# A change to a kernel

A Trainium2 kernel in Tile for eight cores. Each change is traced through the code before it is run; then its result is given, and at the end why.

## The inputs

From the reference program:

~~~python
kernel_name = 'mk_decoder_preln_d1_seqx_r8_6a9439'
~~~

The reference program's inputs, by name, type and shape, before any split over the cores:

~~~text
x: bfloat16 [4, 256, 128]
ctx_1024: bfloat16 [4, 64, 128]
L0_attn_w_qkv: bfloat16 [128, 384]
L0_attn_ln_w: bfloat16 [128]
L0_attn_w_proj: bfloat16 [128, 128]
L0_xattn_ln_gamma: bfloat16 [128]
L0_xattn_ln_beta: bfloat16 [128]
L0_xattn_w_q: bfloat16 [128, 1024]
L0_xattn_w_kv: bfloat16 [128, 2048]
L0_xattn_w_out: bfloat16 [1024, 128]
L0_xattn_b_out: bfloat16 [128]
L0_xattn_gate: bfloat16 [1]
L0_ffn_router_w: bfloat16 [16, 128]
L0_ffn_bias: bfloat16 [16]
L0_ffn_gate_w: bfloat16 [16, 128, 128]
L0_ffn_up_w: bfloat16 [16, 128, 128]
L0_ffn_down_w: bfloat16 [16, 128, 128]
L0_ffn_sh_gate_w: bfloat16 [128, 256]
L0_ffn_sh_up_w: bfloat16 [128, 256]
L0_ffn_sh_down_w: bfloat16 [256, 128]
~~~

## The kernel

This version passes the check below.

~~~python
import ml_dtypes
import numpy as np
import concourse.bass as bass
import concourse.tile as tile
from concourse import mybir
DP = ("core_a", "core_b", "hbm")
F32 = mybir.dt.float32
F32R = mybir.dt.float32r
F16 = mybir.dt.float16
BF = mybir.dt.bfloat16
I32 = mybir.dt.int32
ALU = mybir.AluOpType
ACT = mybir.ActivationFunctionType
AX = mybir.AxisListType
def input_shard_spec():
    return {
        "x": (("core_a", "core_b"), "hbm", None),
        "ctx_1024": (("core_a", "core_b"), None, None),
    }
def _consts():
    p = np.arange(128)
    mask_t = np.where((p[:, None] % 32) > np.arange(32)[None, :], -1e30, 0.0)
    mask_s = np.where(np.arange(32)[None, :] > (p[:, None] % 32), -1e30, 0.0)
    ones_bd = (p[:, None] // 32 == (np.arange(128)[None, :] // 8) % 4).astype(np.float64)
    blk2 = (p[:, None] // 64 == np.arange(2)[None, :]).astype(np.float64)
    c = np.concatenate([mask_t, mask_s, ones_bd, blk2], axis=1)
    return np.ascontiguousarray(c.astype(ml_dtypes.bfloat16))
def kernel(tc: tile.TileContext, ins: dict, outs: list) -> None:
    nc = tc.nc
    sp = nc.sync
    P = 128
    cst = nc.inline_tensor(_consts(), name="kconsts")
    low = nc.inline_tensor(
        np.ascontiguousarray(np.broadcast_to(np.r_[-2.0 - np.arange(16) * 2.0**-19, 3e38], (128, 17)).astype(np.float32)), name="klow"
    )
    with tc.sbuf_pool(name="sb", bufs=1) as sb, tc.psum_pool(name="ps", bufs=1) as ps:
        def st(shape, dt, name):
            return sb.tile(list(shape), dt, name=name)
        def bank(i, shape, dt, name):
            return ps.tile(list(shape), dt, name=name, tag="b%d" % i)
        mine = st([P, 128], BF, "mine")
        every = st([P, 8, 128], BF, "every")
        ET = mybir.EngineType
        with tc.manual_schedule(engines={ET.PE, ET.DVE, ET.Activation, ET.Pool, ET.SP}):
            _body(tc, nc, ins, st, bank, cst, low, mine)
        with tc.collective(replica_groups=[list(range(8))], shared_outs=[every[:]], sems=1) as cc:
            (recv,) = cc.sems
            cc.remote_dma_broadcast_einops(every[:], mine[:], remote_sem=recv, repeat="R (q i) f -> S (R q) i f", sizes={"i": 8})
            cc.wait_inc(recv, 16, acquire=[every[:]])
        sp.dma_start(
            out=outs[0][:, :, :].flatten_outer_dims().rearrange("(p i) f -> p i f", i=8), in_=every[:]
        )
def _body(tc, nc, ins, st, bank, cst, low, mine):
    P = 128
    pe, act, dve, pool, sp = nc.tensor, nc.scalar, nc.vector, nc.gpsimd, nc.sync
    x_sb = st([P, 128], BF, "x_sb")
    wqkv = st([P, 384], BF, "wqkv")
    ctx = st([64, 128], BF, "ctx")
    cs_t = st([P, 194], BF, "cs_t")
    lnw = st([P, 128], BF, "lnw")
    wkv = st([P, 2048], BF, "wkv")
    wq2 = st([P, 1024], BF, "wq2")
    wp = st([P, 128], BF, "wp")
    wo2 = st([P, 8, 128], BF, "wo2")
    gb = st([P, 2], BF, "gb")
    gate = st([P, 1], BF, "gate")
    bo = st([1, 128], BF, "bo")
    rw = st([16, 128], BF, "rw")
    rbias = st([P, 16], BF, "rbias")
    masked = st([P, 17], F32, "masked")
    gw = st([P, 18, 128], BF, "gw")
    uw = st([P, 18, 128], BF, "uw")
    dw = st([P, 18, 128], BF, "dw")
    sp.dma_start(out=x_sb[:], in_=ins["x"][:, :, :].flatten_outer_dims())
    act.dma_start(out=wqkv[:], in_=ins["L0_attn_w_qkv"][:, :])
    sp.dma_start(out=ctx[:], in_=ins["ctx_1024"][:, :, :].flatten_outer_dims())
    act.dma_start(out=lnw[:], in_=ins["L0_attn_ln_w"][:].unsqueeze(0).broadcast_to([P, 128]))
    sp.dma_start(out=cs_t[:], in_=cst[:, :])
    sp.dma_start(out=wkv[:], in_=ins["L0_xattn_w_kv"][:, :])
    sp.dma_start(out=wq2[:], in_=ins["L0_xattn_w_q"][:, :])
    sp.dma_start(out=wp[:], in_=ins["L0_attn_w_proj"][:, :])
    sp.dma_start(out=wo2[:], in_=ins["L0_xattn_w_out"][:, :].rearrange("(j p) n -> p j n", p=128))
    sp.dma_start(out=gw[:, 16:18, :], in_=ins["L0_ffn_sh_gate_w"][:, :].rearrange("d (s f) -> d s f", s=2))
    sp.dma_start(out=uw[:, 16:18, :], in_=ins["L0_ffn_sh_up_w"][:, :].rearrange("d (s f) -> d s f", s=2))
    sp.dma_start(out=gw[:, 0:16, :], in_=ins["L0_ffn_gate_w"][:, :, :].rearrange("e d f -> d e f"))
    sp.dma_start(out=uw[:, 0:16, :], in_=ins["L0_ffn_up_w"][:, :, :].rearrange("e d f -> d e f"))
    sp.dma_start(out=dw[:, 16:18, :], in_=ins["L0_ffn_sh_down_w"][:, :].rearrange("(s f) d -> f s d", s=2))
    sp.dma_start(out=dw[:, 0:16, :], in_=ins["L0_ffn_down_w"][:, :, :].rearrange("e f d -> f e d"))
    ident_t = st([P, 128], BF, "ident")
    id16_t = st([P, 128], F16, "id16")
    onesf = st([P, 128], BF, "onesf")
    kh = st([P, 4, 136], F16, "kh")
    kl = st([P, 4, 136], F16, "kl")
    vh = st([P, 4, 136], F16, "vh")
    vl = st([P, 4, 136], F16, "vl")
    qh = st([P, 4, 160], F16, "qh")
    ql = st([P, 4, 160], F16, "ql")
    dve.memset(onesf[:], 1.0)
    pool.affine_select(
        out=ident_t[:], in_=onesf[:], pattern=[[-1, 128]], compare_op=ALU.is_equal, fill=0.0, base=0, channel_multiplier=1
    )
    pool.tensor_copy(id16_t[:], ident_t[:])
    ident, id16, ones = ident_t[:], id16_t[:], onesf[:]
    c5 = st([P, 4], F32, "c5")
    dve.memset(c5[:, 1:2], 1e-10)
    dve.memset(c5[:, 2:3], -0.5)
    for t in (kh, qh, kl, ql, vh, vl):
        dve.memset(t[:].rearrange("p a x -> p (a x)").bitcast(F32), 0.0)
    pool.dma_start(out=gb[:, 0:1], in_=ins["L0_xattn_ln_gamma"][:].unsqueeze(1))
    pool.dma_start(out=gb[:, 1:2], in_=ins["L0_xattn_ln_beta"][:].unsqueeze(1))
    pool.dma_start(out=gate[:], in_=ins["L0_xattn_gate"][:].unsqueeze(0).broadcast_to([P, 1]))
    w2 = st([P, 128], F32, "w2")
    pool.tensor_tensor(out=w2[:], in0=lnw[:], in1=lnw[:], op=ALU.mult)
    pool.dma_start(out=bo[:], in_=ins["L0_xattn_b_out"][:].unsqueeze(0))
    pool.dma_start(out=rw[:], in_=ins["L0_ffn_router_w"][:, :])
    pool.dma_start(out=rbias[:], in_=ins["L0_ffn_bias"][:].unsqueeze(0).broadcast_to([P, 16]))
    pool.dma_start(out=masked[:], in_=low[:, :])
    mask_t = cs_t[:, 0:32]
    mask_s = cs_t[:, 32:64]
    ones_bd = cs_t[:, 64:192]
    blk2 = cs_t[:, 192:194]
    act.preload_act_table_set("natural_log_exp_and_others")
    def kview(t):
        return t[:, :, 0:128].rearrange("p a (r e) -> p a r e", e=32)[:, :, :, 0:8]
    def qview(t):
        return t[:, :, 0:32]
    def kflat(t, a):
        return t[:].rearrange("p a x -> p (a x)")[:, a * 128:(a + 1) * 128]
    x1t = bank(5, [P, 128], F32, "x1")
    x1 = x1t[:]
    fill_rhs = ones.unsqueeze(1).broadcast_to([P, 2, 128])
    wcount = [0]
    def warm(n, b):
        t = bank(b, [P, 256], F32, "warm%d" % wcount[0])
        wcount[0] += 1
        for k in range(n):
            pe.matmul(t[:], ones, fill_rhs, start=True, stop=True)
    warm(8, 7)
    xT_ps = bank(0, [P, 128], BF, "xT_ps")
    pe.transpose(xT_ps[:], x_sb[:], ident)
    xT = st([P, 128], BF, "xT")
    dve.tensor_copy(xT[:], xT_ps[:])
    pe.matmul(x1, ident, x_sb[:], start=True, stop=False, skip_group_check=True)
    warm(1, 7)
    cs_ps = bank(2, [P, 384], F32, "cs_ps")
    csb = st([P, 384], F32, "csb")
    qkv = bank(1, [P, 384], F32, "qkv")
    sl = [slice(128, 256), slice(0, 128), slice(256, 384)]
    for i in range(2):
        pe.matmul(cs_ps[:, sl[i]], ones, wqkv[:, sl[i]], start=True, stop=True)
    for i in range(3):
        pe.matmul(qkv[:, sl[i]], xT[:], wqkv[:, sl[i]], start=True, stop=True)
    cs2_ps = bank(4, [P, 128], F32, "cs2_ps")
    pe.matmul(cs2_ps[:], ones, wqkv[:, sl[2]], start=True, stop=True)
    act.copy(csb[:, sl[0]], cs_ps[:, sl[0]])
    act.copy(csb[:, sl[1]], cs_ps[:, sl[1]])
    act.copy(csb[:, sl[2]], cs2_ps[:])
    cT_ps = bank(6, [P, 64], BF, "cT_ps")
    pe.transpose(cT_ps[:], ctx[:], ident[0:64, 0:64])
    cT = st([P, 64], BF, "cT")
    ST = bank(3, [P, 512], F32, "ST")
    pe.matmul(ST[:], ident, mask_t.unsqueeze(1).broadcast_to([P, 16, 32]), start=True, stop=False)
    warm(4, 7)
    stt = st([P, 6], F32, "stt")
    mv = st([P, 2], F32, "mv")
    nmu = st([P, 1], F32, "nmu")
    epsp = st([P, 1], F32, "epsp")
    qk = st([P, 2, 128], F32, "qk")
    ss = st([P, 3], F32, "ss")
    junk = st([P, 2, 128], F32, "junk")
    dve.bn_stats(stt[:], x_sb[:])
    dve.bn_aggr(mv[:], stt[:])
    dve.tensor_scalar(out=nmu[:], in0=mv[:, 0:1], scalar1=-1.0, scalar2=None, op0=ALU.mult)
    dve.tensor_scalar(out=epsp[:], in0=mv[:, 1:2], scalar1=1e-5, scalar2=1e-6, op0=ALU.add, op1=ALU.mult)
    dve.tensor_scalar(out=ss[:, 2:3], in0=mv[:, 1:2], scalar1=1e-5, scalar2=128.0 * (1.0 - 1e-6), op0=ALU.add, op1=ALU.mult)
    dve.scalar_tensor_tensor(out=qk[:, 1, :], in0=csb[:, 128:256], scalar=nmu[:], in1=qkv[:, 128:256], op0=ALU.mult, op1=ALU.add)
    act.activation(out=junk[:, 1, :], in_=qk[:, 1, :], func=ACT.Square, accum_out=ss[:, 1:2])
    dve.scalar_tensor_tensor(out=qk[:, 0, :], in0=csb[:, 0:128], scalar=nmu[:], in1=qkv[:, 0:128], op0=ALU.mult, op1=ALU.add)
    dve.scalar_tensor_tensor(
        out=junk[:, 0, :], in0=qk[:, 0, :], scalar=1.0, in1=qk[:, 0, :], op0=ALU.mult, op1=ALU.mult, accum_out=ss[:, 0:1]
    )
    lns = st([P, 3], F32, "lns")
    rqk = st([P, 3], F32, "rqk")
    act.activation(out=lns[:], in_=ss[:], func=ACT.Ln, bias=epsp[:], scale=1.0 / 128)
    act.activation(out=rqk[:], in_=lns[:], func=ACT.Exp, scale=-0.5)
    kw = st([P, 128], F32, "kw")
    vc = st([P, 128], F32, "vc")
    dve.scalar_tensor_tensor(out=kw[:], in0=qk[:, 1, :], scalar=float(8.0**-0.5), in1=w2[:], op0=ALU.mult, op1=ALU.mult)
    dve.scalar_tensor_tensor(out=vc[:], in0=csb[:, 256:384], scalar=nmu[:], in1=qkv[:, 256:384], op0=ALU.mult, op1=ALU.add)
    kr = "p (r a d) -> p a r d"
    qr = "p (r e) -> p r e"
    kw_v = kw[:].rearrange(kr, r=4, a=4)
    vc_v = vc[:].rearrange(kr, r=4, a=4)
    q_v = qk[:, 0, :].rearrange(qr, r=4)
    dve.tensor_scalar(out=kview(kh), in0=kw_v, scalar1=rqk[:, 1:2], scalar2=None, op0=ALU.mult)
    act.activation(out=qview(qh), in_=q_v, func=ACT.Copy, scale=rqk[:, 0:1])
    kn = st([P, 128], F32, "kn")
    qn = st([P, 128], F32, "qn")
    vn = st([P, 128], F32, "vn")
    act.activation(out=qn[:], in_=qk[:, 0, :], func=ACT.Copy, scale=rqk[:, 0:1])
    dve.tensor_scalar(out=kn[:], in0=kw[:], scalar1=rqk[:, 1:2], scalar2=None, op0=ALU.mult)
    dve.tensor_tensor(out=kview(kl), in0=kn[:].rearrange(kr, r=4, a=4), in1=kview(kh), op=ALU.subtract)
    pool.tensor_tensor(out=qview(ql), in0=qn[:].rearrange(qr, r=4), in1=qview(qh), op=ALU.subtract)
    act.activation(out=kview(vh), in_=vc_v, func=ACT.Copy, scale=rqk[:, 2:3])
    def gv(t):
        return t[:].rearrange("p g (a k) -> p a g k", k=32)
    def pv(t, o):
        return t[:, o:o + 4, :].rearrange("p a (g k) -> p a g k", k=32)
    S = bank(1, [P, 512], F32, "S")
    thk_ps = bank(0, [P, 4, 128], F16, "thk_ps")
    thq_ps = bank(4, [P, 4, 128], F16, "thq_ps")
    tlk_ps = bank(2, [P, 4, 128], F16, "tlk_ps")
    kTh = st([P, 4, 128], F16, "kTh")
    qTh = st([P, 4, 128], F16, "qTh")
    kTl = st([P, 4, 128], F16, "kTl")
    qTl = st([P, 4, 128], F16, "qTl")
    pe.matmul(S[:], ident, mask_s.unsqueeze(1).broadcast_to([P, 16, 32]), start=True, stop=False)
    warm(3, 7)
    for t, src in ((thk_ps, kh), (thq_ps, qh), (tlk_ps, kl)):
        for a in range(4):
            pe.transpose(t[:, a, :], kflat(src, a), id16)
    dve.tensor_copy(cT[:], cT_ps[:])
    vbh = st([P, 4, 128], F16, "vbh")
    vbl = st([P, 4, 128], F16, "vbl")
    def vb_mm(src, dst):
        for g in range(4):
            for a in range(4):
                pe.matmul(dst[32 * a:32 * a + 32, g, :], ident[:, 32 * g:32 * g + 32], kflat(src, a), start=True, stop=True)
    vbh_ps = bank(7, [P, 4, 128], F32, "vbh_ps")
    vb_mm(vh, vbh_ps)
    tlq_ps = bank(6, [P, 4, 128], F16, "tlq_ps")
    for a in range(4):
        pe.transpose(tlq_ps[:, a, :], kflat(ql, a), id16)
    dve.tensor_copy(gv(kTh), pv(thk_ps, 0))
    dve.tensor_copy(gv(qTh), pv(thq_ps, 0))
    dve.tensor_scalar(out=vn[:], in0=vc[:], scalar1=rqk[:, 2:3], scalar2=None, op0=ALU.mult)
    pool.tensor_tensor(out=kview(vl), in0=vn[:].rearrange(kr, r=4, a=4), in1=kview(vh), op=ALU.subtract)
    act.copy(gv(kTl), pv(tlk_ps, 0))
    act.copy(gv(qTl), pv(tlq_ps, 0))
    k2_ps = bank(0, [P, 8, 64], F32, "k2_ps")
    for g in range(4):
        pe.matmul(S[:, 128 * g:128 * g + 128], qTh[:, g, :], kTh[:, g, :], start=False, stop=(g == 3))
    for g in range(4):
        pe.matmul(ST[:, 128 * g:128 * g + 128], kTh[:, g, :], qTh[:, g, :], start=False, stop=False)
    for j in range(8):
        pe.matmul(k2_ps[:, j, :], wkv[:, 128 * j:128 * j + 128], cT[:], start=True, stop=True)
    for kt, qt in ((kTl, qTh),):
        for g in range(4):
            pe.matmul(ST[:, 128 * g:128 * g + 128], kt[:, g, :], qt[:, g, :], start=False, stop=False)
    for kt, qt in ((kTh, qTl),):
        for g in range(4):
            pe.matmul(ST[:, 128 * g:128 * g + 128], kt[:, g, :], qt[:, g, :], start=False, stop=False)
    tg = st([P, 2], F32, "tg")
    bt = st([1, 128], F32R, "bt")
    one1 = st([1, 128], F32R, "one1")
    pool.tensor_copy(one1[:], onesf[0:1, :])
    nm = st([P, 16], BF, "nm")
    dve.tensor_reduce(nm[:], S[:].rearrange("p (g k) -> p g k", k=32), axis=AX.X, op=ALU.max, negate=True)
    k2 = st([P, 8, 64], F16, "k2")
    v2 = st([P, 8, 64], F16, "v2")
    act.activation(out=tg[:, 0:1], in_=gate[:], func=ACT.Exp, scale=2.0)
    act.activation(out=k2[:], in_=k2_ps[:], func=ACT.Copy, scale=0.125)
    for g in range(4):
        for a in range(4):
            i = 4 * g + a
            pe.matmul(
                ST[32 * a:32 * a + 32, 128 * g:128 * g + 128],
                nm[:, i:i + 1].broadcast_to([P, 32]),
                ident,
                start=False,
                stop=(g == 3),
            )
    vbl_ps = bank(2, [P, 4, 128], F32, "vbl_ps")
    vb_mm(vl, vbl_ps)
    v2_ps = bank(6, [P, 8, 64], F32, "v2_ps")
    for j in range(8):
        pe.matmul(v2_ps[:, j, :], wkv[:, 1024 + 128 * j:1024 + 128 * j + 128], cT[:], start=True, stop=True)
    PT = st([P, 4, 128], F16, "PT")
    act.activation(out=PT[:].rearrange("p g c -> p (g c)"), in_=ST[:], func=ACT.Exp)
    wqT_ps = bank(1, [P, 4, 128], BF, "wqT_ps")
    wqT2_ps = bank(3, [P, 4, 128], BF, "wqT2_ps")
    for j in range(4):
        pe.transpose(wqT_ps[:, j, :], wq2[:, 128 * j:128 * j + 128], ident)
    wqT = st([P, 8, 128], BF, "wqT")
    dve.tensor_copy(vbh[:], vbh_ps[:])
    dve.tensor_copy(vbl[:], vbl_ps[:])
    dve.tensor_scalar(out=tg[:, 0:1], in0=tg[:, 0:1], scalar1=1.0, scalar2=None, op0=ALU.add)
    dve.tensor_copy(wqT[:, 0:4, :], wqT_ps[:])
    dve.reciprocal(tg[:, 1:2], tg[:, 0:1])
    dve.tensor_scalar(out=tg[:, 0:1], in0=tg[:, 1:2], scalar1=-2.0, scalar2=1.0, op0=ALU.mult, op1=ALU.add)
    L_ps = bank(0, [P, 128], F32, "L_ps")
    for r in range(4):
        pe.matmul(
            L_ps[32 * r:32 * r + 32, :], ones_bd[:, 32 * r:32 * r + 32], PT[:, :, 32 * r:32 * r + 32], start=True, stop=True
        )
    rL = st([P, 128], F32, "rL")
    lnL = st([P, 128], F32, "lnL")
    act.activation(out=lnL[:], in_=L_ps[:], func=ACT.Ln)
    act.activation(out=rL[:], in_=lnL[:], func=ACT.Exp, scale=-1.0)
    act.copy(v2[:], v2_ps[:])
    yT = bank(4, [P, 128], F32, "yT")
    for g in range(4):
        for vb, first in ((vbh, True), (vbl, False)):
            for r in range(4):
                o = yT[32 * r:32 * r + 32, 32 * g:32 * g + 32]
                pe.matmul(o, vb[:, g, 32 * r:32 * r + 32], PT[:, g, 32 * r:32 * r + 32], start=first, stop=not first)
    for j in range(4):
        pe.transpose(wqT2_ps[:, j, :], wq2[:, 512 + 128 * j:640 + 128 * j], ident)
    wpr = st([P, 128], F32R, "wpr")
    pool.tensor_copy(wpr[:], wp[:])
    gbf = st([P, 2], F32, "gbf")
    pool.tensor_copy(gbf[:], gb[:])
    gs = st([P, 8], F32, "gs")
    pool.memset(gs[:, 4:8], -3e38)
    th1 = st([P, 17], F32, "th1")
    pool.memset(th1[:, 16:17], 2e-20)
    bias2 = st([P, 4, 2, 4], F32, "bias2")
    bias2v = bias2[:].rearrange("p g d e -> p g (d e)")
    for d in range(2):
        pool.tensor_scalar(
            out=bias2[:, :, d, :], in0=rbias[:].rearrange("p (g e) -> p g e", e=4), scalar1=2.0, scalar2=1.0, op0=ALU.mult, op1=ALU.add
        )
    yn = st([P, 128], F32R, "yn")
    dve.tensor_tensor(out=yn[:], in0=yT[:], in1=rL[:], op=ALU.mult)
    dve.tensor_copy(wqT[:, 4:8, :], wqT2_ps[:])
    dve.tensor_scalar(out=bt[:], in0=bo[:], scalar1=tg[0:1, 0:1], scalar2=None, op0=ALU.mult)
    G = st([P, 2, 512], F16, "G")
    U = st([P, 2, 4, 128], F16, "U")
    gps = [bank(2, [P, 8, 64], F32, "gp0"), bank(0, [P, 8, 64], F32, "gp1")]
    for j in range(8):
        for par in range(2):
            pe.matmul(
                gps[par][:, j, :], wqT[64 * par:64 * par + 64, j, :], k2[64 * par:64 * par + 64, j, :], start=True, stop=True
            )
    pe.matmul(x1, yn[:], wpr[:], start=False, stop=True, skip_group_check=True)
    act.copy(G[:, 0, :], gps[0][:].rearrange("p j k -> p (j k)"))
    act.copy(G[:, 1, :], gps[1][:].rearrange("p j k -> p (j k)"))
    def layer_stats(src, tag):
        s6 = st([P, 6], F32, "s6" + tag)
        m2 = st([P, 2], F32, "m2" + tag)
        dve.bn_stats(s6[:], src)
        dve.bn_aggr(m2[:], s6[:])
        return m2
    ups = [bank(6, [P, 4, 128], F32, "up0"), bank(7, [P, 4, 128], F32, "up1")]
    for par in range(2):
        for j in range(8):
            h2 = j % 2
            pe.matmul(
                ups[par][64 * h2:64 * h2 + 64, j // 2, :],
                v2[64 * par:64 * par + 64, j, :],
                wo2[64 * par:64 * par + 64, j, :],
                start=True,
                stop=True,
            )
    rwT_ps = bank(3, [P, 16], BF, "rwT_ps")
    pe.transpose(rwT_ps[:], rw[:], ident[0:16, 0:16])
    warm(8, 4)
    mv2 = layer_stats(x1, "b")
    ln2 = st([P, 1], F32, "ln2")
    rstd2 = st([P, 1], F32, "rstd2")
    act.activation(out=ln2[:], in_=mv2[:, 1:2], func=ACT.Ln, bias=c5[:, 1:2], scale=1.0 + 1e-5)
    act.activation(out=rstd2[:], in_=ln2[:], func=ACT.Exp, scale=-0.5)
    rwT = st([P, 16], BF, "rwT")
    act.activation(out=rwT[:], in_=rwT_ps[:], func=ACT.Copy, scale=0.5)
    act.activation(out=U[:, 0, :, :], in_=ups[0][:], func=ACT.Copy, scale=tg[:, 0:1])
    act.activation(out=U[:, 1, :, :], in_=ups[1][:], func=ACT.Copy, scale=tg[:, 0:1])
    xn2 = st([P, 128], F16, "xn2")
    dve.tensor_scalar(out=xn2[:], in0=x1, scalar1=mv2[:, 0:1], scalar2=rstd2[:], op0=ALU.subtract, op1=ALU.mult)
    xn2_ps = bank(3, [P, 128], F16, "xn2_ps")
    pe.transpose(xn2_ps[:], xn2[:], id16)
    xnT = st([P, 128], F16, "xnT")
    warm(3, 4)
    dve.tensor_scalar(out=xnT[:], in0=xn2_ps[:], scalar1=gbf[:, 0:1], scalar2=gbf[:, 1:2], op0=ALU.mult, op1=ALU.add)
    S2 = [bank(1, [P, 512], F32, "S2a"), bank(4, [P, 512], F32, "S2b")]
    ST2 = [bank(2, [P, 4, 128], F32, "ST2a"), bank(0, [P, 4, 128], F32, "ST2b")]
    for par in range(2):
        pe.matmul(S2[par][:], xnT[:], G[:, par, :], start=True, stop=True)
    for par in range(2):
        for jj in range(4):
            pe.matmul(ST2[par][:, jj, :], G[:, par, 128 * jj:128 * jj + 128], xnT[:], start=(jj == 0), stop=False)
    nm2 = st([P, 2, 8], BF, "nm2")
    PT2 = st([P, 2, 4, 128], F16, "PT2")
    rl = st([P, 16], F16, "rl")
    PN = st([P, 2, 4, 128], F16, "PN")
    l_ps = [None, None]
    rlB = [None, None]
    for par in range(2):
        dve.tensor_reduce(nm2[:, par, :], S2[par][:].rearrange("p (h k) -> p h k", k=64), axis=AX.X, op=ALU.max, negate=True)
        for j in range(8):
            h2 = j % 2
            pe.matmul(
                ST2[par][64 * h2:64 * h2 + 64, j // 2, :],
                nm2[:, par, j:j + 1].broadcast_to([P, 64]),
                ident,
                start=False,
                stop=(j >= 6),
            )
        act.activation(out=PT2[:, par, :, :], in_=ST2[par][:], func=ACT.Exp)
        if par == 0:
            pe.matmul(x1, one1[:], bt[:], start=False, stop=False, skip_group_check=True)
            rs_ps = bank(3, [P, 16], F32, "rs_ps")
            pe.matmul(rs_ps[:], ones, rwT[:], start=True, stop=True)
            nrs = st([P, 16], F32, "nrs")
            warm(2, 7)
    warm(3, 7)
    dve.tensor_scalar(out=nrs[:], in0=rs_ps[:], scalar1=-1.0, scalar2=None, op0=ALU.mult)
    act.preload_act_table_set("silu_and_others")
    def denominators_mm(par):
        l_ps[par] = bank(3 if par == 0 else 1, [P, 8], F32, "l_ps%d" % par)
        for jj in range(4):
            pe.matmul(l_ps[par][:, 2 * jj:2 * jj + 2], PT2[:, par, jj, :], blk2, start=True, stop=True)
    def recip(par):
        with nc.allow_low_precision(reason="fp16 softmax denominators"):
            dve.reciprocal(rl[:, 8 * par:8 * par + 8], l_ps[par][:])
    def spread(par):
        rlB[par] = bank(6 if par == 0 else 4, [P, 4, 128], F16, "rlB%d" % par)
        for j in range(8):
            h2 = j % 2
            pe.transpose(
                rlB[par][64 * h2:64 * h2 + 64, j // 2, :], rl[:, 8 * par + j:8 * par + j + 1].broadcast_to([P, 64]), id16
            )
    denominators_mm(0)
    recip(0)
    x1T_t = bank(2, [P, 128], F32, "x1T")
    x1T = x1T_t[:]
    pe.matmul(x1T, x_sb[:], ident, start=True, stop=False)
    pe.matmul(x1T, wpr[:], yn[:], start=False, stop=False)
    pe.matmul(x1T, bt[:], one1[:], start=False, stop=False)
    warm(1, 7)
    denominators_mm(1)
    spread(0)
    recip(1)
    dve.tensor_tensor(out=PN[:, 0, :, :], in0=rlB[0][:], in1=PT2[:, 0, :, :], op=ALU.mult)
    spread(1)
    dve.tensor_tensor(out=PN[:, 1, :, :], in0=rlB[1][:], in1=PT2[:, 1, :, :], op=ALU.mult)
    for par in range(2):
        for jj in range(4):
            last = par == 1 and jj == 3
            pe.matmul(x1, PN[:, par, jj, :], U[:, par, jj, :], start=False, stop=last, skip_group_check=True)
        for jj in range(4):
            last = par == 1 and jj == 3
            pe.matmul(x1T, U[:, par, jj, :], PN[:, par, jj, :], start=False, stop=last)
    s63 = st([P, 6], F32, "s6c")
    mv3 = st([P, 2], F32, "m2c")
    xh = st([P, 128], BF, "xh")
    xl = st([P, 128], BF, "xl")
    dve.bn_stats(s63[:], x1)
    act.copy(xh[:], x1T)
    dve.bn_aggr(mv3[:], s63[:])
    rstd3 = st([P, 1], F32, "rstd3")
    v3 = st([P, 1], F32, "v3")
    dve.tensor_scalar(out=v3[:], in0=mv3[:, 1:2], scalar1=1e-5, scalar2=None, op0=ALU.add)
    pool.tensor_tensor(out=rstd3[:], in0=v3[:], in1=c5[:, 2:3], op=ALU.pow)
    dve.tensor_tensor(out=xl[:], in0=x1T, in1=xh[:], op=ALU.subtract)
    warm(4, 7)
    lg = bank(4, [P, 16], F32, "lg")
    pe.matmul(lg[:], xh[:], rwT[:], start=True, stop=False)
    pe.matmul(lg[:], xl[:], rwT[:], start=False, stop=True)
    lgc = st([P, 16], F32, "lgc")
    dve.scalar_tensor_tensor(out=lgc[:], in0=nrs[:], scalar=mv3[:, 0:1], in1=lg[:], op0=ALU.mult, op1=ALU.add)
    th = st([P, 16], F32, "th")
    act.activation(out=th[:], in_=lgc[:], func=ACT.Tanh, scale=rstd3[:])
    hh = st([P, 128], BF, "hh")
    dve.tensor_scalar(out=hh[:], in0=x1, scalar1=mv3[:, 0:1], scalar2=rstd3[:], op0=ALU.subtract, op1=ALU.mult)
    warm(4, 7)
    hT_ps = bank(4, [P, 128], BF, "hT_ps")
    pe.transpose(hT_ps[:], hh[:], ident)
    hT = st([P, 128], BF, "hT")
    act.copy(hT[:], hT_ps[:])
    grp = [(16, 2), (0, 4), (4, 4), (8, 4), (12, 4)]
    GB = [0, 1, 2, 0, 1]
    UB = [3, 6, 7, 3, 6]
    gp_t, up_t, sg_t, a1_t, us_t, a2_t = [{} for _ in range(6)]
    def gateup(i):
        gate_mm(i)
        up_mm(i)
    def gate_mm(i):
        e0, n = grp[i]
        gp_t[i] = bank(GB[i], [P, n, 128], F32, "gps%d" % i)
        for k in range(n):
            pe.matmul(gp_t[i][:, k, :], gw[:, e0 + k, :], hT[:], start=True, stop=True)
    def up_mm(i):
        e0, n = grp[i]
        up_t[i] = bank(UB[i], [P, n, 128], F32, "ups%d" % i)
        for k in range(n):
            pe.matmul(up_t[i][:, k, :], uw[:, e0 + k, :], hT[:], start=True, stop=True)
    def silu(i):
        sg_t[i] = st([P, grp[i][1], 128], BF, "sg%d" % i)
        act.activation(out=sg_t[i][:], in_=gp_t[i][:], func=ACT.Silu)
    def up_copy(i):
        us_t[i] = st([P, grp[i][1], 128], BF, "us%d" % i)
        act.copy(us_t[i][:], up_t[i][:])
    def a1(i, eng):
        a1_t[i] = st([P, grp[i][1], 128], BF, "a1%d" % i)
        eng.tensor_tensor(out=a1_t[i][:], in0=us_t[i][:] if i in us_t else up_t[i][:], in1=sg_t[i][:], op=ALU.mult)
    gateup(0)
    silu(0)
    s2 = st([P, 4, 2, 4], F32, "s2")
    thv = th[:].rearrange("p (g e) -> p g e", e=4)
    dve.tensor_tensor(out=s2[:], in0=thv.unsqueeze(2).broadcast_to([P, 4, 2, 4]), in1=bias2[:], op=ALU.add)
    s2f = s2[:].rearrange("p g d e -> p g (d e)")
    pr = st([P, 4, 6], F32, "pr")
    dve.tensor_tensor(out=pr[:, :, 0:4], in0=s2f[:, :, 0:4], in1=s2f[:, :, 1:5], op=ALU.add)
    dve.tensor_tensor(out=pr[:, :, 4:6], in0=s2f[:, :, 0:2], in1=s2f[:, :, 2:4], op=ALU.add)
    dve.tensor_scalar(out=th1[:, 0:16], in0=th[:], scalar1=1.0, scalar2=None, op0=ALU.add)
    dve.tensor_reduce(gs[:, 0:4], pr[:], axis=AX.X, op=ALU.max)
    gateup(1)
    silu(1)
    gateup(2)
    silu(2)
    up_copy(2)
    a1(2, pool)
    t8 = st([P, 8], F32, "t8")
    dve.max(t8[:], gs[:])
    gm = st([P, 4], I32, "gm")
    dve.tensor_scalar(out=gm[:], in0=gs[:, 0:4], scalar1=t8[:, 1:2], scalar2=None, op0=ALU.is_ge)
    dve.copy_predicated(
        masked[:, 0:16].rearrange("p (g e) -> p g e", e=4), gm[:].unsqueeze(2).broadcast_to([P, 4, 4]), s2f[:, :, 0:4]
    )
    e8 = st([P, 8], F32, "e8")
    dve.max(e8[:], masked[:, 0:16])
    tw = st([P, 17], BF, "tw")
    tws = st([P, 1], F32, "tws")
    dve.scalar_tensor_tensor(out=tw[:], in0=masked[:], scalar=e8[:, 3:4], in1=th1[:], op0=ALU.is_ge, op1=ALU.mult, accum_out=tws[:])
    cB = [bank(4, [P, 8, 128], BF, "cBa"), bank(2, [P, 8, 128], BF, "cBb")]
    def spread_cw(h):
        for e in range(8):
            pe.transpose(cB[h][:, e, :], tw[:, 8 * h + e:8 * h + e + 1].broadcast_to([P, 128]), ident)
    def down(i, src, acc, first, last):
        e0, n = grp[i]
        for k in range(n):
            pe.matmul(acc, src[:, k, :], dw[:, e0 + k, :], start=first and k == 0, stop=last and k == n - 1, skip_group_check=True)
    a1(0, dve)
    a1(1, dve)
    spread_cw(0)
    gate_mm(3)
    silu(3)
    spread_cw(1)
    up_mm(3)
    gate_mm(4)
    silu(4)
    down(0, a1_t[0], x1, False, True)
    x2s = st([P, 128], F32, "x2s")
    up_mm(4)
    up_copy(4)
    act.copy(x2s[:], x1)
    routed = bank(7, [P, 128], F32, "routed")
    def a2(i):
        a2_t[i] = st([P, 4, 128], BF, "a2%d" % i)
        o = 4 * ((i - 1) % 2)
        dve.tensor_tensor(out=a2_t[i][:], in0=cB[(i - 1) // 2][:, o:o + 4, :], in1=a1_t[i][:], op=ALU.mult)
    rtw = st([P, 1], F32, "rtw")
    dve.reciprocal(rtw[:], tws[:])
    dve.tensor_scalar(out=rtw[:], in0=rtw[:], scalar1=2.5, scalar2=None, op0=ALU.mult)
    a2(1)
    a1(3, dve)
    down(1, a2_t[1], routed[:], True, False)
    a2(2)
    down(2, a2_t[2], routed[:], False, False)
    a2(3)
    down(3, a2_t[3], routed[:], False, False)
    a1(4, dve)
    a2(4)
    down(4, a2_t[4], routed[:], False, True)
    dve.scalar_tensor_tensor(out=mine[:], in0=routed[:], scalar=rtw[:], in1=x2s[:], op0=ALU.mult, op1=ALU.add)
~~~

## The check

Each version is built for the chip and then run in the instruction-level simulator with its race detector on. The run must end, and the outputs must be finite and agree with the reference within bounds. A version can fail by a data race, a semaphore race, a deadlock, NaN or inf, wrong values, a read of memory that it has not written, or a refusal by the build. The simulator fills memory that was never written with NaN and refuses most reads of bytes that still belong to an earlier tile. Tile gives a tile its slot at its first write; tiles of one tag take their slots in the order in which the code first writes them, while other ready work may be reordered; a deadlock over slots is found when the kernel is built.

## Change 1, to the kernel above

~~~diff
--- before.py
+++ after.py
@@ -39,17 +39,20 @@
         def bank(i, shape, dt, name):
             return ps.tile(list(shape), dt, name=name, tag="b%d" % i)
         mine = st([P, 128], BF, "mine")
-        every = st([P, 8, 128], BF, "every")
+        every = [st([64, 8, 128], BF, "every%d" % h) for h in range(2)]
         ET = mybir.EngineType
         with tc.manual_schedule(engines={ET.PE, ET.DVE, ET.Activation, ET.Pool, ET.SP}):
             _body(tc, nc, ins, st, bank, cst, low, mine)
-        with tc.collective(replica_groups=[list(range(8))], shared_outs=[every[:]], sems=1) as cc:
-            (recv,) = cc.sems
-            cc.remote_dma_broadcast_einops(every[:], mine[:], remote_sem=recv, repeat="R (q i) f -> S (R q) i f", sizes={"i": 8})
-            cc.wait_inc(recv, 16, acquire=[every[:]])
-        sp.dma_start(
-            out=outs[0][:, :, :].flatten_outer_dims().rearrange("(p i) f -> p i f", i=8), in_=every[:]
-        )
+        out = outs[0][:, :, :].flatten_outer_dims().rearrange("(p h i) f -> h p i f", h=2, i=8)
+        with tc.collective(replica_groups=[list(range(8))], shared_outs=[t[:] for t in every], sems=2) as cc:
+            for h in range(2):
+                cc.remote_dma_broadcast_einops(
+                    every[h][:], mine[64 * h:64 * h + 64, :], remote_sem=cc.sems[h], repeat="R (q i) f -> S (R q) i f", sizes={"i": 8}
+                )
+            for h in range(2):
+                cc.wait_inc(cc.sems[h], 16, acquire=[every[h][:]])
+        for h, eng in enumerate((nc.sync, nc.scalar)):
+            eng.dma_start(out=out[h], in_=every[h][:])
 def _body(tc, nc, ins, st, bank, cst, low, mine):
     P = 128
     pe, act, dve, pool, sp = nc.tensor, nc.scalar, nc.vector, nc.gpsimd, nc.sync
@@ -91,8 +94,9 @@
     onesf = st([P, 128], BF, "onesf")
     kh = st([P, 4, 136], F16, "kh")
     kl = st([P, 4, 136], F16, "kl")
-    vh = st([P, 4, 136], F16, "vh")
-    vl = st([P, 4, 136], F16, "vl")
+    vh = st([P, 128], F16, "vh")
+    vl = st([P, 128], F16, "vl")
+    sel = st([P, 4, 4, 32], F16, "sel")
     qh = st([P, 4, 160], F16, "qh")
     ql = st([P, 4, 160], F16, "ql")
     dve.memset(onesf[:], 1.0)
@@ -104,8 +108,9 @@
     c5 = st([P, 4], F32, "c5")
     dve.memset(c5[:, 1:2], 1e-10)
     dve.memset(c5[:, 2:3], -0.5)
-    for t in (kh, qh, kl, ql, vh, vl):
+    for t in (kh, qh, kl, ql):
         dve.memset(t[:].rearrange("p a x -> p (a x)").bitcast(F32), 0.0)
+    dve.tensor_copy(sel[:], id16_t[:].rearrange("p (g k) -> p g k", k=32).unsqueeze(2).broadcast_to([P, 4, 4, 32]))
     pool.dma_start(out=gb[:, 0:1], in_=ins["L0_xattn_ln_gamma"][:].unsqueeze(1))
     pool.dma_start(out=gb[:, 1:2], in_=ins["L0_xattn_ln_beta"][:].unsqueeze(1))
     pool.dma_start(out=gate[:], in_=ins["L0_xattn_gate"][:].unsqueeze(0).broadcast_to([P, 1]))
@@ -126,6 +131,10 @@
         return t[:, :, 0:32]
     def kflat(t, a):
         return t[:].rearrange("p a x -> p (a x)")[:, a * 128:(a + 1) * 128]
+    perm = st([P, 128], BF, "perm")
+    pool.tensor_copy(
+        perm[:].rearrange("p (h q i) -> p q h i", h=2, q=8), ident.rearrange("p (q h i) -> p q h i", h=2, q=8)
+    )
     x1t = bank(5, [P, 128], F32, "x1")
     x1 = x1t[:]
     fill_rhs = ones.unsqueeze(1).broadcast_to([P, 2, 128])
@@ -140,7 +149,7 @@
     pe.transpose(xT_ps[:], x_sb[:], ident)
     xT = st([P, 128], BF, "xT")
     dve.tensor_copy(xT[:], xT_ps[:])
-    pe.matmul(x1, ident, x_sb[:], start=True, stop=False, skip_group_check=True)
+    pe.matmul(x1, perm[:], x_sb[:], start=True, stop=False, skip_group_check=True)
     warm(1, 7)
     cs_ps = bank(2, [P, 384], F32, "cs_ps")
     csb = st([P, 384], F32, "csb")
@@ -190,18 +199,16 @@
     kr = "p (r a d) -> p a r d"
     qr = "p (r e) -> p r e"
     kw_v = kw[:].rearrange(kr, r=4, a=4)
-    vc_v = vc[:].rearrange(kr, r=4, a=4)
     q_v = qk[:, 0, :].rearrange(qr, r=4)
     dve.tensor_scalar(out=kview(kh), in0=kw_v, scalar1=rqk[:, 1:2], scalar2=None, op0=ALU.mult)
     act.activation(out=qview(qh), in_=q_v, func=ACT.Copy, scale=rqk[:, 0:1])
     kn = st([P, 128], F32, "kn")
     qn = st([P, 128], F32, "qn")
-    vn = st([P, 128], F32, "vn")
     act.activation(out=qn[:], in_=qk[:, 0, :], func=ACT.Copy, scale=rqk[:, 0:1])
     dve.tensor_scalar(out=kn[:], in0=kw[:], scalar1=rqk[:, 1:2], scalar2=None, op0=ALU.mult)
     dve.tensor_tensor(out=kview(kl), in0=kn[:].rearrange(kr, r=4, a=4), in1=kview(kh), op=ALU.subtract)
     pool.tensor_tensor(out=qview(ql), in0=qn[:].rearrange(qr, r=4), in1=qview(qh), op=ALU.subtract)
-    act.activation(out=kview(vh), in_=vc_v, func=ACT.Copy, scale=rqk[:, 2:3])
+    act.activation(out=vh[:], in_=vc[:], func=ACT.Copy, scale=rqk[:, 2:3])
     def gv(t):
         return t[:].rearrange("p g (a k) -> p a g k", k=32)
     def pv(t, o):
@@ -220,21 +227,13 @@
         for a in range(4):
             pe.transpose(t[:, a, :], kflat(src, a), id16)
     dve.tensor_copy(cT[:], cT_ps[:])
-    vbh = st([P, 4, 128], F16, "vbh")
-    vbl = st([P, 4, 128], F16, "vbl")
-    def vb_mm(src, dst):
-        for g in range(4):
-            for a in range(4):
-                pe.matmul(dst[32 * a:32 * a + 32, g, :], ident[:, 32 * g:32 * g + 32], kflat(src, a), start=True, stop=True)
-    vbh_ps = bank(7, [P, 4, 128], F32, "vbh_ps")
-    vb_mm(vh, vbh_ps)
     tlq_ps = bank(6, [P, 4, 128], F16, "tlq_ps")
     for a in range(4):
         pe.transpose(tlq_ps[:, a, :], kflat(ql, a), id16)
     dve.tensor_copy(gv(kTh), pv(thk_ps, 0))
-    dve.tensor_copy(gv(qTh), pv(thq_ps, 0))
-    dve.tensor_scalar(out=vn[:], in0=vc[:], scalar1=rqk[:, 2:3], scalar2=None, op0=ALU.mult)
-    pool.tensor_tensor(out=kview(vl), in0=vn[:].rearrange(kr, r=4, a=4), in1=kview(vh), op=ALU.subtract)
+    act.copy(gv(qTh)[:, 2:4], pv(thq_ps, 0)[:, 2:4])
+    dve.tensor_copy(gv(qTh)[:, 0:2], pv(thq_ps, 0)[:, 0:2])
+    dve.scalar_tensor_tensor(out=vl[:], in0=vc[:], scalar=rqk[:, 2:3], in1=vh[:], op0=ALU.mult, op1=ALU.subtract)
     act.copy(gv(kTl), pv(tlk_ps, 0))
     act.copy(gv(qTl), pv(tlq_ps, 0))
     k2_ps = bank(0, [P, 8, 64], F32, "k2_ps")
@@ -242,11 +241,18 @@
         pe.matmul(S[:, 128 * g:128 * g + 128], qTh[:, g, :], kTh[:, g, :], start=False, stop=(g == 3))
     for g in range(4):
         pe.matmul(ST[:, 128 * g:128 * g + 128], kTh[:, g, :], qTh[:, g, :], start=False, stop=False)
-    for j in range(8):
-        pe.matmul(k2_ps[:, j, :], wkv[:, 128 * j:128 * j + 128], cT[:], start=True, stop=True)
+    vbh = st([P, 4, 128], F16, "vbh")
+    vbl = st([P, 4, 128], F16, "vbl")
+    def vb_mm(src, dst):
+        for g in range(4):
+            pe.matmul(dst[:, g, :], sel[:, g, :, :].rearrange("p a k -> p (a k)"), src[:], start=True, stop=True)
     for kt, qt in ((kTl, qTh),):
         for g in range(4):
             pe.matmul(ST[:, 128 * g:128 * g + 128], kt[:, g, :], qt[:, g, :], start=False, stop=False)
+    vbh_ps = bank(7, [P, 4, 128], F32, "vbh_ps")
+    vb_mm(vh, vbh_ps)
+    for j in range(8):
+        pe.matmul(k2_ps[:, j, :], wkv[:, 128 * j:128 * j + 128], cT[:], start=True, stop=True)
     for kt, qt in ((kTh, qTl),):
         for g in range(4):
             pe.matmul(ST[:, 128 * g:128 * g + 128], kt[:, g, :], qt[:, g, :], start=False, stop=False)
@@ -282,8 +288,8 @@
     for j in range(4):
         pe.transpose(wqT_ps[:, j, :], wq2[:, 128 * j:128 * j + 128], ident)
     wqT = st([P, 8, 128], BF, "wqT")
-    dve.tensor_copy(vbh[:], vbh_ps[:])
-    dve.tensor_copy(vbl[:], vbl_ps[:])
+    dve.tensor_tensor(out=vbh[:], in0=vbh_ps[:], in1=ones_bd.unsqueeze(1).broadcast_to([P, 4, 128]), op=ALU.mult)
+    dve.tensor_tensor(out=vbl[:], in0=vbl_ps[:], in1=ones_bd.unsqueeze(1).broadcast_to([P, 4, 128]), op=ALU.mult)
     dve.tensor_scalar(out=tg[:, 0:1], in0=tg[:, 0:1], scalar1=1.0, scalar2=None, op0=ALU.add)
     dve.tensor_copy(wqT[:, 0:4, :], wqT_ps[:])
     dve.reciprocal(tg[:, 1:2], tg[:, 0:1])
@@ -321,18 +327,29 @@
             out=bias2[:, :, d, :], in0=rbias[:].rearrange("p (g e) -> p g e", e=4), scalar1=2.0, scalar2=1.0, op0=ALU.mult, op1=ALU.add
         )
     yn = st([P, 128], F32R, "yn")
-    dve.tensor_tensor(out=yn[:], in0=yT[:], in1=rL[:], op=ALU.mult)
+    q4 = "p (q h i) -> p q h i"
+    dve.tensor_tensor(
+        out=yn[:].rearrange("p (h q i) -> p q h i", h=2, q=8),
+        in0=yT[:].rearrange(q4, h=2, q=8),
+        in1=rL[:].rearrange(q4, h=2, q=8),
+        op=ALU.mult,
+    )
     dve.tensor_copy(wqT[:, 4:8, :], wqT2_ps[:])
     dve.tensor_scalar(out=bt[:], in0=bo[:], scalar1=tg[0:1, 0:1], scalar2=None, op0=ALU.mult)
     G = st([P, 2, 512], F16, "G")
     U = st([P, 2, 4, 128], F16, "U")
     gps = [bank(2, [P, 8, 64], F32, "gp0"), bank(0, [P, 8, 64], F32, "gp1")]
-    for j in range(8):
+    for j in range(4):
         for par in range(2):
             pe.matmul(
                 gps[par][:, j, :], wqT[64 * par:64 * par + 64, j, :], k2[64 * par:64 * par + 64, j, :], start=True, stop=True
             )
     pe.matmul(x1, yn[:], wpr[:], start=False, stop=True, skip_group_check=True)
+    for j in range(4, 8):
+        for par in range(2):
+            pe.matmul(
+                gps[par][:, j, :], wqT[64 * par:64 * par + 64, j, :], k2[64 * par:64 * par + 64, j, :], start=True, stop=True
+            )
     act.copy(G[:, 0, :], gps[0][:].rearrange("p j k -> p (j k)"))
     act.copy(G[:, 1, :], gps[1][:].rearrange("p j k -> p (j k)"))
     def layer_stats(src, tag):
@@ -396,12 +413,10 @@
                 stop=(j >= 6),
             )
         act.activation(out=PT2[:, par, :, :], in_=ST2[par][:], func=ACT.Exp)
-        if par == 0:
-            pe.matmul(x1, one1[:], bt[:], start=False, stop=False, skip_group_check=True)
-            rs_ps = bank(3, [P, 16], F32, "rs_ps")
-            pe.matmul(rs_ps[:], ones, rwT[:], start=True, stop=True)
-            nrs = st([P, 16], F32, "nrs")
-            warm(2, 7)
+    pe.matmul(x1, one1[:], bt[:], start=False, stop=False, skip_group_check=True)
+    rs_ps = bank(3, [P, 16], F32, "rs_ps")
+    pe.matmul(rs_ps[:], ones, rwT[:], start=True, stop=True)
+    nrs = st([P, 16], F32, "nrs")
     warm(3, 7)
     dve.tensor_scalar(out=nrs[:], in0=rs_ps[:], scalar1=-1.0, scalar2=None, op0=ALU.mult)
     act.preload_act_table_set("silu_and_others")
@@ -423,7 +438,7 @@
     recip(0)
     x1T_t = bank(2, [P, 128], F32, "x1T")
     x1T = x1T_t[:]
-    pe.matmul(x1T, x_sb[:], ident, start=True, stop=False)
+    pe.matmul(x1T, x_sb[:], perm[:], start=True, stop=False)
     pe.matmul(x1T, wpr[:], yn[:], start=False, stop=False)
     pe.matmul(x1T, bt[:], one1[:], start=False, stop=False)
     warm(1, 7)
@@ -433,13 +448,17 @@
     dve.tensor_tensor(out=PN[:, 0, :, :], in0=rlB[0][:], in1=PT2[:, 0, :, :], op=ALU.mult)
     spread(1)
     dve.tensor_tensor(out=PN[:, 1, :, :], in0=rlB[1][:], in1=PT2[:, 1, :, :], op=ALU.mult)
-    for par in range(2):
-        for jj in range(4):
-            last = par == 1 and jj == 3
-            pe.matmul(x1, PN[:, par, jj, :], U[:, par, jj, :], start=False, stop=last, skip_group_check=True)
-        for jj in range(4):
-            last = par == 1 and jj == 3
-            pe.matmul(x1T, U[:, par, jj, :], PN[:, par, jj, :], start=False, stop=last)
+    def u_mm(par, lo, hi):
+        for jj in range(lo, hi):
+            pe.matmul(x1, PN[:, par, jj, :], U[:, par, jj, :], start=False, stop=(par == 1 and jj == 3), skip_group_check=True)
+    def uT_mm(par, lo, hi):
+        for jj in range(lo, hi):
+            pe.matmul(x1T, U[:, par, jj, :], PN[:, par, jj, :], start=False, stop=(par == 1 and jj == 3))
+    u_mm(0, 0, 4)
+    uT_mm(0, 0, 1)
+    u_mm(1, 0, 4)
+    uT_mm(0, 1, 4)
+    uT_mm(1, 0, 4)
     s63 = st([P, 6], F32, "s6c")
     mv3 = st([P, 2], F32, "m2c")
     xh = st([P, 128], BF, "xh")
@@ -468,20 +487,25 @@
     hT = st([P, 128], BF, "hT")
     act.copy(hT[:], hT_ps[:])
     grp = [(16, 2), (0, 4), (4, 4), (8, 4), (12, 4)]
-    GB = [0, 1, 2, 0, 1]
-    UB = [3, 6, 7, 3, 6]
+    GB = [3, 1, 2, 0, 2]
+    UB = [3, 6, 7, 1, 3]
     gp_t, up_t, sg_t, a1_t, us_t, a2_t = [{} for _ in range(6)]
     def gateup(i):
         gate_mm(i)
         up_mm(i)
     def gate_mm(i):
         e0, n = grp[i]
-        gp_t[i] = bank(GB[i], [P, n, 128], F32, "gps%d" % i)
+        if i == 0:
+            both = bank(3, [P, 4, 128], F32, "gups0")
+            gp_t[0], up_t[0] = both[:, 0:2, :], both[:, 2:4, :]
+        else:
+            gp_t[i] = bank(GB[i], [P, n, 128], F32, "gps%d" % i)
         for k in range(n):
             pe.matmul(gp_t[i][:, k, :], gw[:, e0 + k, :], hT[:], start=True, stop=True)
     def up_mm(i):
         e0, n = grp[i]
-        up_t[i] = bank(UB[i], [P, n, 128], F32, "ups%d" % i)
+        if i > 0:
+            up_t[i] = bank(UB[i], [P, n, 128], F32, "ups%d" % i)
         for k in range(n):
             pe.matmul(up_t[i][:, k, :], uw[:, e0 + k, :], hT[:], start=True, stop=True)
     def silu(i):
@@ -519,10 +543,11 @@
     )
     e8 = st([P, 8], F32, "e8")
     dve.max(e8[:], masked[:, 0:16])
+    a1(0, dve)
     tw = st([P, 17], BF, "tw")
     tws = st([P, 1], F32, "tws")
     dve.scalar_tensor_tensor(out=tw[:], in0=masked[:], scalar=e8[:, 3:4], in1=th1[:], op0=ALU.is_ge, op1=ALU.mult, accum_out=tws[:])
-    cB = [bank(4, [P, 8, 128], BF, "cBa"), bank(2, [P, 8, 128], BF, "cBb")]
+    cB = [bank(4, [P, 8, 128], BF, "cBa"), None]
     def spread_cw(h):
         for e in range(8):
             pe.transpose(cB[h][:, e, :], tw[:, 8 * h + e:8 * h + e + 1].broadcast_to([P, 128]), ident)
@@ -530,17 +555,17 @@
         e0, n = grp[i]
         for k in range(n):
             pe.matmul(acc, src[:, k, :], dw[:, e0 + k, :], start=first and k == 0, stop=last and k == n - 1, skip_group_check=True)
-    a1(0, dve)
+    gate_mm(3)
+    up_mm(3)
+    silu(3)
+    spread_cw(0)
     a1(1, dve)
-    spread_cw(0)
-    gate_mm(3)
-    silu(3)
-    spread_cw(1)
-    up_mm(3)
     gate_mm(4)
     silu(4)
     down(0, a1_t[0], x1, False, True)
     x2s = st([P, 128], F32, "x2s")
+    cB[1] = bank(6, [P, 8, 128], BF, "cBb")
+    spread_cw(1)
     up_mm(4)
     up_copy(4)
     act.copy(x2s[:], x1)
~~~

### Trace

**Step 1. Hunks.**
- `every` becomes two [64, 8, 128] BF tiles; the collective takes two semaphores and two broadcasts, from `mine[0:64]` and `mine[64:128]`; two output DMAs, on SP and ACT.
- `vh`, `vl` become [P, 128]; new `sel` [P, 4, 4, 32] F16; two memsets go.
- New `perm`, written on Pool, used in the two `x_sb` matmuls.
- `vc_v`, `vn` go; `vh` is written flat.
- `qTh` copy split over ACT and DVE; `vl` fused; `vb_mm` and `vbh_ps` (b7) move, with `k2_ps` (b0) after them; masks by `ones_bd`.
- `yn` is written with permuted columns; the `gps` loop is split around an x1 matmul.
- Bias matmul and `rs_ps` (b3) leave the `par` loop; `warm(2, 7)` goes.
- Final x1/x1T matmuls are reordered.
- `GB`, `UB` change; expert group 0 shares one b3 tile; `cBb` moves from b2 to b6; `a1` and PE order change.

**Step 2. Does the row permutation close?** `perm[p, 64h+8q+i] = ident[p, 16q+8h+i]`. As the stationary operand it gives `x1[64h+8q+i] = x[16q+8h+i]`. Row 0 takes 0, row 8 (h=0, q=1) takes 16, row 64 takes 8, row 127 takes 127. As the moving operand in `pe.matmul(x1T, x_sb[:], perm[:], ...)` it permutes columns identically. `yn` views its output as `(h q i)` and its inputs as `(q h i)`, both ordered q h i, so token 16q+8h+i goes to column 64h+8q+i. Sender R's half h has 64 rows as q=8, i=8, landing on partition 8R+q. The output view `(p h i)` puts that at row 16(8R+q)+8h+i = 128R+16q+8h+i, the original row. R=7, q=7, h=1, i=7 gives 1023.

**Step 3. Does anything between x1 and `mine` depend on token order?** The causal masks enter S and ST, before `yn`. Cross attention lets all 128 tokens see all 64 keys without a mask; `nm2`, `l_ps` and `rlB` derive from permuted tokens on both sides. Router, experts and layer norms work per token. `hT` comes from x1, `xh` and `xl` from x1T, both permuted. The order is consistent.

**Step 4. Is the value layout equal to the old one?** Formerly `kflat(vh, a)` started at flat 128a, and row a at 136a, so (r, d) sat at column 8a+32r+d, its own column in `vc`; other columns were zero. Neighbours stay out: for a=3 row 2 ends at 375 and the window starts at 384. Now `dst[32a+k, g, x]` = `v[32g+k, x]`, since `sel[p,g,a,k] = id16[p, 32g+k]`. `ones_bd[p, x]` is 1 where p//32 equals (x//8)%4, that is, column group a. Multiplying yields the same tile. `vl = vc*rqk - vh` equals the old difference. `id16_t` is written by Pool before the `sel` copy, and `cs_t` by DMA. The mask multiply has one PSUM input only, which VectorE permits by the Trainium skill's page on PSUM.

**Step 5. Does splitting the `qTh` copy collide in b4?** ACT reads a=2..3 and DVE a=0..1 of the one tile `thq_ps`, same bank. The Trainium skill's PSUM page makes two engines reading one bank and quadrant together an error. Tile's bank tracking serializes a same-bank pair of engines within a tensor; DVE follows ACT. The `qTh` destinations are disjoint, and the S matmul reads them after both.

**Step 6. PE waits in the attention part.** `vb_mm(vh)` needs `vh` from ACT, issued before `kTl`. The b7 predecessor is `warm(3, 7)`, with no reader. `k2_ps` needs `thk_ps` read by DVE, which is emitted earlier. ST stays open while b7 and b0 are written; `first_mm` clears only its own bank. `perm` on Pool sits behind `w2`, which waits for the `lnw` DMA; no PE result stands before it, so no cycle arises.

**Step 7. Moved bias and `rs_ps`.** `xn2` reads x1 before S2 can run, so the bias still enters after the normalisation. `rs_ps` follows `xn2_ps` in b3; `nrs` is read before `l_ps0` takes b3. `nrs` is allocated before its write. The removed `warm(2, 7)` had no reader.

**Step 8. Accumulation order.** `u_mm` covers par 0 and 1, jj 0..3, stopping at (1,3); `uT_mm` covers (0,0), (0,1..3), (1,0..3), stopping last. x1 is b5 and x1T b2, so neither clears the other. `bn_stats` follows the last x1 matmul. In the `gps` split, j=0..3 and 4..7 cover all eight, and x1 is in another bank.

**Step 9. Slots in the expert part.**
- b3: `l_ps0`, `gups0`, `ups4`. `gups0` is 4·128·4 = 2048 bytes. Its readers are `silu(0)` and `a1(0, dve)`, both emitted before `up_mm(4)`. No matmul there accumulates, so the later starts lose no data. `silu(0)` follows both gate and up matmuls, so bank tracking holds it behind them.
- b1: `l_ps1`, `gps1`, `ups3`; needs `silu(1)`, emitted earlier on ACT.
- b2: `x1T`, `gps2`, `gps4`; needs `xh`, `xl`, then `silu(2)`.
- b0: `ST2b`, `gps3`; needs the second Exp.
- b6: `rlB0`, `ups1`, `cBb`; needs `a1(1, dve)`, emitted before `spread_cw(1)`.
- b7: `ups2`, `routed`; needs `up_copy(2)`.

**Step 10. Can those waits form a ring?** PE: groups 0, 1, 2, gate 3, up 3, `spread_cw(0)`, gate 4, `down(0)`, `spread_cw(1)`, up 4. DVE: `a1(0)`, `tw`, `a1(1)`, then `a2(1)`. `tw` needs `th` and constants, not a later PE step. `a1(1)` needs `ups1` and `sg1`. ACT: silu 0, 1, 2, `up_copy(2)`, silu 3, 4, `up_copy(4)`; each waits on PE work earlier than the PE work waiting on it. `cB[1]` is filled before `spread_cw(1)` and before `a2(3)` reads it. No ring.

**Step 11. The collective.** Each half has its own semaphore and destination, so no increment of one half can satisfy the other's wait. Each wait stays at 16 although q fell from 16 to 8. If the count is per sender (8 senders, 2 each), 16 stands; the increment code is not printed, so this stays open. Both output DMAs follow an `acquire` of their own tile and write disjoint DRAM rows. Source partitions 64..127 going to 0..63 is a DMA move, not a lane operation.

**Step 12. Operand forms.** `yn` has three free dimensions, as the `s2` addition also has through its broadcast. `sel` and `vh` are both F16. SBUF growth is a few KiB at most.

**Step 13. Weighing.** No printed line yields a fault. The riskiest access is `cBb` in b6 over `ups1`, closed by `a1(1, dve)` ahead of `spread_cw(1)`; next is the 16 in `wait_inc` on half broadcasts, resting on builder code not shown. The forecast is that the version passes.

Verdict before the run: it passes the check (chance of passing: 83 in 100).

### Result

The version passed the check.

## Why change 1 passed

A near version read memory that it had not written, or went out of bounds:

~~~text
concourse.bass_interp.WorkerFailure: Worker process crashed during simulation: 2 (exit code 1), 3 (exit code 1), 4 (exit code 1), 5 (exit code 1), 6 (exit code 1), 7 (exit code 1)
Worker 2 raised ValueError: every0_101: access pattern [[8192, 8], [1, 8192]] at element offset 0, with 2-byte elements, spans bytes [0, 16384) of each partition, counted from the tensor's first byte there, but the tensor's bytes there are [0, 2048). On trn2 a run past the end does not wrap into the next partition: it lands on whatever is allocated after the tensor in the same one. Keep the access inside the tensor, or allocate one tensor that covers the whole range
[cut]
~~~

From that version to this one:

~~~diff
--- before.py
+++ after.py
@@ -44,5 +44,5 @@
         with tc.manual_schedule(engines={ET.PE, ET.DVE, ET.Activation, ET.Pool, ET.SP}):
             _body(tc, nc, ins, st, bank, cst, low, mine)
-        out = outs[0][:, :, :].flatten_outer_dims().rearrange("(r h q i) f -> h r q i f", r=8, h=2, i=8)
+        out = outs[0][:, :, :].flatten_outer_dims().rearrange("(p h i) f -> h p i f", h=2, i=8)
         with tc.collective(replica_groups=[list(range(8))], shared_outs=[t[:] for t in every], sems=2) as cc:
             for h in range(2):
@@ -53,5 +53,5 @@
                 cc.wait_inc(cc.sems[h], 16, acquire=[every[h][:]])
         for h, eng in enumerate((nc.sync, nc.scalar)):
-            eng.dma_start(out=out[h], in_=every[h][:].rearrange("(r q) i f -> r q i f", r=8))
+            eng.dma_start(out=out[h], in_=every[h][:])
 def _body(tc, nc, ins, st, bank, cst, low, mine):
     P = 128
@@ -132,4 +132,8 @@
     def kflat(t, a):
         return t[:].rearrange("p a x -> p (a x)")[:, a * 128:(a + 1) * 128]
+    perm = st([P, 128], BF, "perm")
+    pool.tensor_copy(
+        perm[:].rearrange("p (h q i) -> p q h i", h=2, q=8), ident.rearrange("p (q h i) -> p q h i", h=2, q=8)
+    )
     x1t = bank(5, [P, 128], F32, "x1")
     x1 = x1t[:]
@@ -146,5 +150,5 @@
     xT = st([P, 128], BF, "xT")
     dve.tensor_copy(xT[:], xT_ps[:])
-    pe.matmul(x1, ident, x_sb[:], start=True, stop=False, skip_group_check=True)
+    pe.matmul(x1, perm[:], x_sb[:], start=True, stop=False, skip_group_check=True)
     warm(1, 7)
     cs_ps = bank(2, [P, 384], F32, "cs_ps")
@@ -324,5 +328,11 @@
         )
     yn = st([P, 128], F32R, "yn")
-    dve.tensor_tensor(out=yn[:], in0=yT[:], in1=rL[:], op=ALU.mult)
+    q4 = "p (q h i) -> p q h i"
+    dve.tensor_tensor(
+        out=yn[:].rearrange("p (h q i) -> p q h i", h=2, q=8),
+        in0=yT[:].rearrange(q4, h=2, q=8),
+        in1=rL[:].rearrange(q4, h=2, q=8),
+        op=ALU.mult,
+    )
     dve.tensor_copy(wqT[:, 4:8, :], wqT2_ps[:])
     dve.tensor_scalar(out=bt[:], in0=bo[:], scalar1=tg[0:1, 0:1], scalar2=None, op0=ALU.mult)
@@ -429,5 +439,5 @@
     x1T_t = bank(2, [P, 128], F32, "x1T")
     x1T = x1T_t[:]
-    pe.matmul(x1T, x_sb[:], ident, start=True, stop=False)
+    pe.matmul(x1T, x_sb[:], perm[:], start=True, stop=False)
     pe.matmul(x1T, wpr[:], yn[:], start=False, stop=False)
     pe.matmul(x1T, bt[:], one1[:], start=False, stop=False)
~~~

The place most easily broken is the final `dma_start` from `every[h]`. The deciding rule is on the skill's DMA and SBUF pages, and the message applies it: an SBUF operand's partition comes from dim 0 alone, and later dims run inside that partition.

The near version wrote `every[h][:].rearrange("(r q) i f -> r q i f", r=8)`, splitting 64 partitions into r=8 and q=8. Dim 0 then stepped 8 rows, 8·1024 = 8192 elements, and q became a later step. The message's `[[8192, 8], [1, 8192]]` shows this: a run of 8192 two-byte elements, 16384 bytes, against 8·128·2 = 2048 bytes per partition.

Unpermuted tokens put partition 8r+q at output row 128r+64h+8q+i, which has no single step over the partition. Here `perm` and the regrouped `yn` put token 16q+8h+i in row 64h+8q+i of x1 and in column 64h+8q+i of x1T. The output row becomes 16p+8h+i with p=8r+q, so `"(p h i) f -> h p i f"` matches the plain `every[h][:]`, whose dim 0 steps one row. The reordering moves into the matmul and the free dimension of a VectorE write. The skill's DMA page says the split form builds, runs and mis-addresses on trn2; this kernel was not run on a chip.

The trace in hindsight. No step's conclusion is found false, but Step 7 misnames a tile: it is `rs_ps` that is read, into `nrs`, before `l_ps0` takes b3, while `nrs` itself is read later, by the `lgc` line. Step 2 came nearest to deciding the case: it derived row 16(8R+q)+8h+i, which is one uniform step over p, and its 0, 16, 8, 127 and 1023 recount correctly. Step 11 checked that the output DMAs have an acquire and disjoint rows, but never asked whether the SBUF source keeps its partitions in dim 0, which is what the near version broke. Its doubt about 16 in `wait_inc` rested on unprinted builder code; it closes because each of 8 senders adds 2 per broadcast, whatever q is. The bank, bias and value-layout steps otherwise hold against the code.

To carry over. When a gather is split and its output DMA reordered, check that the SBUF side still names its partitions in dim 0 only. If the order needs two partition dims, see whether token order was permuted earlier so that one uniform step suffices.
